# A change to a kernel

A Trainium2 kernel in Tile. Each change is traced through the code before it is run; then its result is given, and at the end why.

## The inputs

From the reference program:

~~~python
kernel_name = 'mk_flamingo_gated_d2_seqx_r4_040c79'
~~~

The reference program's inputs, by name, type and shape:

~~~text
x: float32 [2, 1024, 256]
ctx_768: float32 [2, 154, 192]
g_xattn: float32 [2]
g_ffn: float32 [2]
L0_xattn_Wq: float32 [256, 1024]
L0_xattn_Wk: float32 [192, 1024]
L0_xattn_Wv: float32 [192, 1024]
L0_xattn_Wo: float32 [1024, 256]
L0_xattn_bo: float32 [256]
L0_ffn_W1: float32 [8, 256, 1024]
L0_ffn_b1: float32 [8, 1024]
L0_ffn_W2: float32 [8, 512, 256]
L0_ffn_b2: float32 [8, 256]
L0_ffn_Wr: float32 [256, 8]
L0_ffn_br: float32 [8]
L1_xattn_Wq: float32 [256, 1024]
L1_xattn_Wk: float32 [192, 1024]
L1_xattn_Wv: float32 [192, 1024]
L1_xattn_Wout: float32 [1024, 256]
L1_xattn_bout: float32 [256]
L1_ffn_cn_w1: float32 [256, 256]
L1_ffn_cn_b1: float32 [256]
L1_ffn_cn_w2: float32 [256, 128]
L1_ffn_cn_b2: float32 [128]
L1_ffn_cn_w3: float32 [128, 64]
L1_ffn_cn_b3: float32 [64]
L1_ffn_cn_w4: float32 [64, 1]
L1_ffn_cn_b4: float32 [1]
L1_ffn_gc_w1: float32 [256, 128]
L1_ffn_gc_b1: float32 [128]
L1_ffn_gc_w2: float32 [128, 64]
L1_ffn_gc_b2: float32 [64]
L1_ffn_gc_w3: float32 [64, 1]
L1_ffn_gc_b3: float32 [1]
L1_ffn_adaptive_range: float32 [1]
~~~

## The kernel

This version passes the check below. Parts that the changes do not touch are left out, as marked.

~~~python
import math
from contextlib import ExitStack
import numpy as np
import concourse.bacc as _bacc
import concourse.bass as bass
import concourse.tile as _tile
from concourse import mybir
from concourse._compat import with_exitstack
from concourse.bass_utils import run_bass_kernel_spmd
F32 = mybir.dt.float32
F16 = mybir.dt.float16
I32 = mybir.dt.int32
U32 = mybir.dt.uint32
AF = mybir.ActivationFunctionType
ALU = mybir.AluOpType
AX = mybir.AxisListType
PSUM = bass.MemoryType.PSUM
DRAM = bass.MemoryType.DRAM
P = 128
D = 256
NTOK = 2048
NT = NTOK // P
NB = 2
KEYS = 308
UNITS = 8
UPAD = 320
NCH = UNITS * UPAD // P
EPS = 1e-5
NE = 8
HID = 512
MT = 2 * NTOK // P + NE - 1
FGAP = 3
QTR = UNITS // 2
SX = 16.0
SW = 64.0
SP = 4096.0
SU = 64.0
class Ordered:
    def __init__(self, tc, engine):
        self.tc, self.engine = tc, engine
    def __getattr__(self, name):
        f = getattr(self.engine, name)
        def call(*a, **k):
            ins = f(*a, **k)
            self.tc.keep_in_program_order(ins)
            return ins
        return call
class Engines:
    def __init__(self, tc):
        nc = tc.nc
        self.vector = Ordered(tc, nc.vector)
        self.scalar = Ordered(tc, nc.scalar)
        self.gpsimd = Ordered(tc, nc.gpsimd)
        self.tensor = Ordered(tc, nc.tensor)
        self.sync = nc.sync
class Plan:
    def __init__(self):
        self.slots, self.now, self.count = {}, -1, 0
    def at(self, slot, rank, f, *a):
        assert slot >= self.now
        self.slots.setdefault(slot, []).append((rank, self.count, f, a))
        self.count += 1
    def run(self):
        while self.slots:
            self.now += 1
            todo = self.slots.get(self.now, [])
            while todo:
                todo.sort(key=lambda e: e[:2])
                rank, _, f, a = todo.pop(0)
                f(*a)
            self.slots.pop(self.now, None)
class Kern:
    def __init__(self, ctx, tc, ins, out):
        self.ctx, self.tc, self.ins, self.out = ctx, tc, ins, out
        self.nc = self.pinned = Engines(tc)
    def free_order(self, on):
        self.nc = self.tc.nc if on else self.pinned
    def split_steps(self, hi, lo, src, scale, act=True):
        nc = self.nc
        def high():
            if act:
                nc.scalar.activation(hi, src, AF.Copy, scale=scale)
            else:
                nc.vector.tensor_scalar_mul(hi, src, scale)
        def low():
            nc.vector.scalar_tensor_tensor(lo, src, scale, hi, ALU.mult, ALU.subtract)
        return high, low
    def split(self, *a, **k):
        for f in self.split_steps(*a, **k):
            f()
    def mm3(self, ps, a, b, first=True, last=True):
        mm = self.nc.tensor.matmul
        mm(ps, a[0], b[0], start=first, stop=False)
        mm(ps, a[0], b[1], start=False, stop=False)
        mm(ps, a[1], b[0], start=False, stop=last)
    def consts(self):
        nc, tc, ins = self.nc, self.tc, self.ins
        cp = self.cp = self.ctx.enter_context(tc.tile_pool(name="const", bufs=1))
        self.nhalf = cp.tile([P, 1], F32, name="nhalf")
        nc.gpsimd.memset(self.nhalf, -0.5)
        g = cp.tile([P, 4], F32, name="gates")
        nc.sync.dma_start(g[:, 0:2], ins["g_xattn"].broadcast_to([P, 2]))
        nc.sync.dma_start(g[:, 2:4], ins["g_ffn"].broadcast_to([P, 2]))
        self.tg = cp.tile([P, 4], F32, name="tgates")
        nc.scalar.activation(self.tg, g, AF.Tanh)
        self.tgu = cp.tile([P, 2], F32, name="tgu")
        nc.vector.tensor_scalar_mul(self.tgu, self.tg[:, 0:2], SU / (SX * SW))
    def layernorm(self, pool, xt, hl):
        nc = self.nc
        st = pool.tile([P, 6], F32, name="ln_st")
        mv = pool.tile([P, 2], F32, name="ln_mv")
        rs = pool.tile([P, 1], F32, name="ln_rs")
        xn = pool.tile([P, D], F32, name="ln_xn")
        def moments():
            nc.vector.bn_stats(st, xt)
            nc.vector.bn_aggr(mv, st)
            nc.gpsimd.tensor_scalar(rs, mv[:, 1:2], EPS, 1.0 / (SX * SX), ALU.add, ALU.mult)
            nc.gpsimd.tensor_tensor(rs, rs, self.nhalf, ALU.pow)
        def scale():
            nc.vector.tensor_scalar(xn, xt, mv[:, 0:1], rs, ALU.subtract, ALU.mult)
        def high():
            nc.scalar.copy(hl[:, 0:D], xn)
        def low():
            nc.gpsimd.tensor_tensor(hl[:, D : 2 * D], xn, hl[:, 0:D], ALU.subtract)
        return moments, scale, high, low
    def load_ctx(self, wpool):
        nc, pool = self.nc, self.cp
        cT = self.ins["ctxT"]
        a = wpool.tile([P, KEYS], F32, name="ctx_a")
        b = wpool.tile([P, KEYS], F32, name="ctx_b")
        nc.sync.dma_start(a, cT[0:P])
        nc.sync.dma_start(b[0:64], cT[P:192])
        nc.sync.dma_start(b[64:128], cT[P:192])
        self.c1 = [pool.tile([P, KEYS], F16, name=f"c1_{i}") for i in range(2)]
        self.c2 = [pool.tile([P, KEYS], F16, name=f"c2_{i}") for i in range(2)]
        self.split(self.c1[0], self.c1[1], a, SX)
        self.split(self.c2[0], self.c2[1], b, SX)
    def ctx_weight(self, pool, w, pair):
        nc = self.nc
        s = slice(pair * D, (pair + 1) * D)
        a = pool.tile([P, D], F32, name="cw_a", bufs=2)
        b = pool.tile([P, D], F32, name="cw_b", bufs=2)
# ... lines 143 to 145 left out
        hi = pool.tile([P, D], F16, name="cw_hi", bufs=2)
        lo = pool.tile([P, D], F16, name="cw_lo", bufs=2)
        st = pool.tile([P, D], F16, name="cw_st", bufs=2)
        def convert():
            self.split(hi, lo, a, SW, act=False)
            nc.vector.tensor_scalar_mul(st, b, SW)
            nc.vector.scalar_tensor_tensor(st[64:128], b[64:128], SW, st[64:128], ALU.mult, ALU.subtract)
        return (hi, lo, st), convert
    def ctx_project(self, ps, w, i):
        mm = self.nc.tensor.matmul
        hi, lo, st = w
        s = slice(i * P, (i + 1) * P)
        o = ps[:, :KEYS]
        mm(o, hi[:, s], self.c1[0], start=True, stop=False)
        mm(o, hi[:, s], self.c1[1], start=False, stop=False)
        mm(o, lo[:, s], self.c1[0], start=False, stop=False)
        mm(o, st[:, s], self.c2[0], start=False, stop=False)
        mm(o, st[0:64, s], self.c2[1][0:64], start=False, stop=True)
    def place(self, dst, ps, u):
        sc = SX / (SX * SW)
        if len(dst) == 1:
            hi, lo = dst[0]
            self.split(hi[:, u, :KEYS], lo[:, u, :KEYS], ps[:, :KEYS], sc)
            return
        for b in range(2):
            hi, lo = dst[b]
            for h in range(2):
                r = slice(h * 64, h * 64 + 64)
                k = slice(h * 154, h * 154 + 154)
                self.split(hi[r, u, k], lo[r, u, k], ps[r, b * 154 : (b + 1) * 154], sc)
    def k_pair(self, layer, KT, pair, wpool, psp):
        w, convert = self.ctx_weight(wpool, self.ins[f"L{layer}_Wk"], pair)
        convert()
        for i in range(2):
            ps = psp.tile([P, 512], F32, name="ps_q")
            self.ctx_project(ps, w, i)
            self.place(KT, ps, 2 * pair + i)
    def v_pair(self, layer, VT, pair, wpool, psp):
        pool, name = psp
        pss = []
        w = {}
        def load():
            w["w"], convert = self.ctx_weight(wpool, self.ins[f"L{layer}_Wv"], pair)
            convert()
        def project():
            for i in range(2):
                ps = pool.tile([P, 512], F32, name=name)
                self.ctx_project(ps, w["w"], i)
                pss.append(ps)
        def evacuate():
            for i in range(2):
                self.place(VT, pss[i], i)
        return load, project, evacuate
    def wo_pair(self, layer, pair, wpool):
        nc = self.nc
        wo = wpool.tile([P, 2, D], F32, name="wo", bufs=2)
        nc.sync.dma_start(
            wo, self.ins[f"L{layer}_Wo"][pair * D : (pair + 1) * D].rearrange("(u p) d -> p u d", p=P)
        )
        wos = [wpool.tile([P, 2, D], F16, name=f"wo_{i}", bufs=2) for i in range(2)]
        self.split(wos[0], wos[1], wo, SW, act=False)
        return wos
    def u_pair(self, layer, U, VT, wos, pair, psp, name):
# ... lines 209 to 211 left out
        for cc, n in ((0, 2), (2, 1), (3, 2)):
            ps = psp.tile([P, 512], F32, name=name)
# ... lines 214 to 226 left out
    def load_wq(self, layer, pool, wpool):
        nc = self.nc
        ws = [pool.tile([P, 2, 1024], F16, name=f"wq_{i}") for i in range(2)]
        for c in range(4):
            s = slice(c * D, (c + 1) * D)
            w = wpool.tile([P, 2, D], F32, name="wq", bufs=2)
            nc.sync.dma_start(w, self.ins[f"L{layer}_Wq"][:, s].rearrange("(k p) d -> p k d", p=P))
            self.split(ws[0][:, :, s], ws[1][:, :, s], w, SW)
        return ws
    def attention(self, layer, KT, U, wq, bo, load_x, get_x, put_x, pools, extra=(), late=None):
        nc = self.nc
        nb = len(KT)
        G = 2 if layer == 0 else 1
# ... lines 240 to 243 left out
        Pb = [[pool.tile([P, UNITS, UPAD], F16, name=f"P{i}_{j}", bufs=1) for j in range(2)] for i in range(2)]
# ... lines 245 to 249 left out
        at = plan.at
        def prepare(t):
            blk, i = divmod(t, nblk)
            if i == 0:
                xTs[blk] = pool.tile([P, 4, nblk * P], F16, name="xT", bufs=2)
            xt = xs[t] = get_x(t)
            hl = xp.tile([P, 2 * D], F16, name="xhl")
            steps = self.layernorm(xp, xt, hl)
            def turn():
                steps[3]()
                nc.gpsimd.tensor_tensor(xt, xt, bo, ALU.add)
                nc.sync.dma_start(xTs[blk][:, :, i * P : (i + 1) * P], hl, transpose=True)
            return (*steps[:3], turn)
        def project(blk, up):
            if up == 0:
                qs[blk] = [pool.tile([P, UNITS, nblk * P], F16, name=f"q{i}", bufs=2) for i in range(2)]
            xT, q = xTs[blk], qs[blk]
            ps = psp.tile([P, 512], F32, name="ps_q")
            for j in range(2):
                u = 2 * up + j
                for k in range(2):
                    self.mm3(
                        ps[:, j * D : (j + 1) * D],
                        [w[:, k, u * P : (u + 1) * P] for w in wq],
                        [xT[:, k, :], xT[:, 2 + k, :]],
                        first=k == 0,
                        last=k == 1,
# ... lines 277 to 279 left out
        def scores(t, g):
# ... lines 281 to 283 left out
            if g == 0:
                Es[t] = (
                    pool.tile([P, UNITS, KEYS], F32, name="E", bufs=2),
                    pool.tile([P, UNITS * G], F32, name="nm", bufs=2),
                    pool.tile([P, UNITS * G], F32, name="sm", bufs=2),
                    pool.tile([P, UNITS * G], F32, name="rc", bufs=2),
                )
            pss_t[t, g] = ps = pss.tile([P, 2, 512], F32, name="ps_s")
# ... lines 292 to 294 left out
        def maxima(t, g):
            nm, ps = Es[t][1], pss_t[t, g]
            hs = slice(g * 2 * G, (g + 1) * 2 * G)
            nc.vector.tensor_reduce(
                nm[:, hs],
                ps[:, :, :KEYS].rearrange("p u (g k) -> p u g k", g=G),
                AX.X,
                ALU.max,
                negate=True,
            )
            nc.vector.tensor_scalar_mul(nm[:, hs], nm[:, hs], c)
        def exponent(t, g):
            E, nm, sm, rc = Es[t]
            ps = pss_t.pop((t, g))
            for j in range(2):
                for h in range(G):
                    i = (2 * g + j) * G + h
                    nc.scalar.activation(
                        E[:, 2 * g + j, h * keys : (h + 1) * keys],
                        ps[:, j, h * keys : (h + 1) * keys],
                        AF.Exp,
                        bias=nm[:, i : i + 1],
                        scale=c,
                        accum_out=sm[:, i : i + 1],
                    )
        def normalize(t, h):
            E, nm, sm, rc = Es[t]
            us = slice(4 * h, 4 * h + 4)
            hs = slice(4 * h * G, (4 * h + 4) * G)
            nc.vector.reciprocal(rc[:, hs], sm[:, hs])
            nc.vector.tensor_scalar_mul(rc[:, hs], rc[:, hs], SP)
            Ev = E[:, us, :].rearrange("p u (g k) -> p (u g) k", g=G)
            nc.gpsimd.tensor_tensor(Ev, Ev, rc[:, hs].unsqueeze(2).broadcast_to([P, 4 * G, keys]), ALU.mult)
        def high(t, h):
            us = slice(4 * h, 4 * h + 4)
            f = nc.vector.tensor_copy if h else nc.scalar.copy
            f(Pb[t % 2][0][:, us, :KEYS], Es[t][0][:, us, :])
        def low(t, h):
            E, Pt = Es[t][0], Pb[t % 2]
            us = slice(4 * h, 4 * h + 4)
            e = nc.gpsimd if h else nc.vector
            e.tensor_tensor(Pt[1][:, us, :KEYS], E[:, us, :], Pt[0][:, us, :KEYS], ALU.subtract)
        def turn_p(t, h):
            Pt = Pb[t % 2]
            if h == 0:
                PTs[t] = [late().tile([P, NCH, P], F16, name=f"PT{i}", bufs=2) for i in range(2)]
            us = slice(4 * h, 4 * h + 4)
            cs = slice(h * NCH // 2, (h + 1) * NCH // 2)
            for i in range(2):
                nc.sync.dma_start(
                    PTs[t][i][:, cs, :], Pt[i][:, us, :].rearrange("p u k -> p (u k)"), transpose=True
                )
        def weighted(t, g):
            b = t // (NT // NB) if nb == 2 else 0
            PT = PTs[t]
            if g == 0:
                pos[t] = pso.tile([P, 512], F32, name="ps_o")
            po = pos[t]
            for ch in range(5 * g, 5 * g + 5):
                self.mm3(
                    po[:, :D],
                    [a[:, ch, :] for a in PT],
                    [a[:, ch, :] for a in U[b]],
                    first=ch == 0,
                    last=ch == NCH - 1,
                )
            if g == 3:
                self.side = po[:, D:]
        front = 5
        def begin(t, slot):
            steps = prepare(t)
            steps[0]()
            at(slot + 2, 4, steps[1])
            at(slot + 3, 4, steps[2])
            at(slot + 4, 6, steps[3])
        def finish(t, slot):
            for d, rank, f in put_x(t, pos.pop(t)[:, :D], xs.pop(t)) or ():
                at(slot + d, rank, f)
        def start_q(blk, up, slot):
            hi, lo = project(blk, up)
            at(slot + 1, 4, hi)
            at(slot + 2, 4, lo)
        for t in range(NT):
            s = 4 * t
            for g in range(4):
                at(s + g, 1, scores, t, g)
                at(s + g, 5, maxima, t, g)
                at(s + g + 1, 0, exponent, t, g)
                at(s + 8 + g, 2, weighted, t, g)
            for h in range(2):
                e = s + 2 * h + 2
                at(e, 6, normalize, t, h)
                at(e + 2, 4, high, t, h)
                at(e + 3, 4, low, t, h)
                if late and e + 3 <= 7:
                    at(7, 11, turn_p, t, h)
                else:
                    at(e + 3, 7, turn_p, t, h)
            at(s + 12, 4, finish, t, s + 12)
            if t % nblk == 0 and t + nblk < NT:
                for up in range(4):
                    at(s + 2 * up + 1, 3, start_q, t // nblk + 1, up, s + 2 * up + 1)
            if t + front < NT:
                at(s, 7, begin, t + front, s)
            if t + front + 2 < NT:
                at(s, 6, load_x, t + front + 2)
        for t in range(min(front + 2, NT)):
            load_x(t)
        for t in range(4):
            for f in prepare(t):
                f()
        yield
        at(1, 7, begin, 4, 1)
        for up in range(QTR):
            for f in project(0, up):
                f()
        for slot, rank, f in extra:
            at(slot, rank, f)
        plan.run()
        yield
    def gated_bias(self, name, gate, pool):
        nc = self.nc
        b = pool.tile([P, D], F32, name=f"gb_{name}")
        nc.sync.dma_start(b, self.ins[name].broadcast_to([P, D]))
        nc.vector.tensor_scalar_mul(b, b, self.tg[:, gate : gate + 1])
        return b
    def layer0_attention(self, x_in, x_out, xsd, w1d, W2, right):
        nc, tc = self.nc, self.tc
        with ExitStack() as es:
            pool = lambda n, b=1, s=es, **k: s.enter_context(tc.tile_pool(name=n, bufs=b, **k))
            psp = pool("a0_psq", 2, space=PSUM)
            pss = pool("a0_pss", 2, space=PSUM)
            pso = pool("a0_pso", 2, space=PSUM)
            kb = ExitStack()
            k0 = pool("a0_kb0", s=kb, side="right")
            k1 = pool("a0_kb1")
            xp = pool("a0_x", 2)
            wk = pool("a0_work")
            tmp = ExitStack()
            wp = pool("a0_w", s=tmp)
            self.load_ctx(wp)
            KT = [[p.tile([P, UNITS, KEYS], F16, name=f"KT{b}_{i}") for i in range(2)] for b, p in enumerate((k0, k1))]
            U = [[p.tile([P, NCH, D], F16, name=f"U{b}_{i}") for i in range(2)] for b, p in enumerate((k0, k1))]
            VT = [
                [[wp.tile([P, 2, UPAD], F16, name=f"VT{r}{b}_{i}") for i in range(2)] for b in range(2)] for r in range(2)
            ]
            for hl in KT:
                for t in hl:
                    nc.gpsimd.memset(t, 0.0)
            xin = {}
            def load_x(t):
                xin[t] = xp.tile([P, D], F32, name="xin", bufs=12)
                nc.sync.dma_start(xin[t], x_in[t * P : (t + 1) * P, :])
            def put_x(t, ps, xb):
                xo = xp.tile([P, D], F32, name="xo")
                nc.vector.scalar_tensor_tensor(xo, ps, 1.0 / (SP * SU), xb, ALU.mult, ALU.add)
                nc.sync.dma_start(x_out[t * P : (t + 1) * P, :], xo)
                return self.route_tile(t, xp, pso, xo, xsd)
            extra = []
            wos = {}
            for p in range(QTR):
                load, project, evacuate = self.v_pair(0, VT[p % 2], p, wp, (pso, "ps_o"))
                def up(p=p):
                    for b in range(2):
                        self.u_pair(0, U[b], VT[p % 2][b], wos[p], p, pso, "ps_o")
                extra += [
                    (p, 4, load),
                    (p, 4, lambda p=p: wos.__setitem__(p, self.wo_pair(0, p, wp))),
                    (p + 1, 3, project),
                    (p + 1, 5, evacuate),
                    (p + 2, 3, up),
                ]
            extra.append((7, 9, tmp.close))
            st = {}
            def open_stage():
                st["p"] = pool("a0_stage")
                st["pt"] = pool("a0_pt")
            extra.append((7, 10, open_stage))
            def w1_steps(i):
                e, k, half = i // 4, i // 2 % 2, i % 2
                cols = slice(half * HID, (half + 1) * HID)
                T = {}
                def load():
                    T["w"] = st["p"].tile([P, HID], F32, name="raw", bufs=3)
                    nc.sync.dma_start(T["w"], self.ins["L0_W1"][e, k * P : (k + 1) * P, cols])
                    T["h"] = [st["p"].tile([P, HID], F16, name=f"w1_{j}", bufs=2) for j in range(2)]
                def store():
                    for j in range(2):
                        nc.sync.dma_start(w1d[j, e, k, :, cols], T["h"][j])
                low = lambda: self.split_steps(*T["h"], T["w"], SW)[1]()
                high = lambda: self.split_steps(*T["h"], T["w"], SW)[0]()
                return load, high, low, store
            for i in range(4 * NE):
                load, high, low, store = w1_steps(i)
                s = 8 + i
                extra += [(s, 8, load), (s + 2, 4, high), (s + 3, 4, low), (s + 3, 8, store)]
            def w2_steps(i):
                e, k = i // 2, slice(i % 2 * 2, i % 2 * 2 + 2)
                T = {}
                def load():
                    T["w"] = st["p"].tile([P, 2, D], F32, name="raw", bufs=3)
                    nc.sync.dma_start(
                        T["w"],
                        self.ins["L0_W2"][e, k.start * P : k.stop * P].rearrange("(k p) d -> p k d", p=P),
                    )
                low = lambda: self.split_steps(W2[0][:, e, k], W2[1][:, e, k], T["w"], SW)[1]()
                high = lambda: self.split_steps(W2[0][:, e, k], W2[1][:, e, k], T["w"], SW)[0]()
                return load, high, low
            def swap():
                kb.close()
                p = pool("w2", s=right, side="right", reuse_waits="tile")
                W2[:] = [p.tile([P, NE, HID // P, D], F16, name=f"W2_{i}") for i in range(2)]
            last = 4 * (NT // NB - 1) + 8 + 3
            extra.append((last, 9, swap))
            for i in range(2 * NE):
                load, high, low = w2_steps(i)
                s = last + 3 + i
                extra += [(s, 8, load), (s + 2, 4, high), (s + 3, 4, low)]
            bo = self.gated_bias("L0_bo", 0, k1)
            steps = self.attention(
                0, KT, U, (wq := []), bo, load_x, xin.pop, put_x, (wk, xp, psp, pss, pso), extra, lambda: st["pt"]
            )
            next(steps)
            for r in VT:
                for b in r:
                    for t in b:
                        nc.gpsimd.memset(t, 0.0)
            for p in range(QTR):
                self.k_pair(0, KT, p, wp, psp)
            wq += self.load_wq(0, k1, wp)
            next(steps)
    def context1(self, KT, VT, wpool, psp):
        nc = self.nc
        for t in VT:
            nc.gpsimd.memset(t[:, :, KEYS:], 0.0)
        for p in range(QTR):
            self.k_pair(1, [KT], p, wpool, psp)
        for p in range(QTR):
            for f in self.v_pair(1, [[t[:, 2 * p : 2 * p + 2] for t in VT]], p, wpool, (psp, "ps_q")):
                f()
    def layer1_attention(self, x1d, ysd, KT, VT, x3, o, sums):
        nc, tc = self.nc, self.tc
        with ExitStack() as es:
            pool = lambda n, b=1, s=es, **k: s.enter_context(tc.tile_pool(name=n, bufs=b, **k))
            psp = pool("a1_psq", 2, space=PSUM)
            pss = pool("a1_pss", 2, space=PSUM)
            pso = pool("a1_pso", 2, space=PSUM)
            kp = pool("a1_k")
            xp = pool("a1_x", 2)
            wk = pool("a1_work")
            bo = self.gated_bias("L1_bo", 1, kp)
            tmp = ExitStack()
            wp = pool("a1_w", s=tmp)
            st = {}
            def open_pt():
                tmp.close()
                st["pt"] = pool("a1_pt")
            xin = {}
            def load_x(t):
                x1 = xp.tile([P, D], F32, name="x1", bufs=7)
                nc.sync.dma_start(x1, x1d[t * P : (t + 1) * P, :])
                xin[t] = [x1]
                for k in range(2):
                    y = xp.tile([P, D], F32, name=f"yg{k}", bufs=7)
                    c = k * NT + t
                    nc.gpsimd.indirect_dma_start(
                        y, None, ysd, bass.IndirectOffsetOnAxis(self.slot[:, c : c + 1], 0)
                    )
                    xin[t].append(y)
            def get_x(t):
                x, *ys = xin.pop(t)
                for k, y in enumerate(ys):
                    xn = x3[:, t, :] if k else xp.tile([P, D], F32, name="xc")
                    nc.vector.scalar_tensor_tensor(xn, y, self.gate[:, k, t : t + 1], x, ALU.mult, ALU.add)
                    x = xn
                return x
            def put_x(t, ps, xb):
                nc.vector.scalar_tensor_tensor(x3[:, t, :], ps, 1.0 / (SP * SU), xb, ALU.mult, ALU.add)
                return self.ffn_tile(t, xp, pso, x3[:, t, :], o, sums)
            U = [kp.tile([P, NCH, D], F16, name=f"U1_{i}") for i in range(2)]
            wq = []
            steps = self.attention(
                1, [KT], [U], wq, bo, load_x, get_x, put_x, (wk, xp, psp, pss, pso), [(3, 0, open_pt)], lambda: st["pt"]
            )
            self.free_order(True)
            for p in range(QTR):
                wos = self.wo_pair(1, p, wp)
                self.u_pair(1, U, [t[:, 2 * p : 2 * p + 2] for t in VT], wos, p, pso, "ps_o")
            wq += self.load_wq(1, kp, wp)
            self.free_order(False)
            next(steps)
            next(steps)
    def moe_consts(self):
        nc, cp = self.nc, self.cp
        self.iota = cp.tile([P, P], F32, name="iota")
        nc.sync.dma_start(self.iota, self.ins["c_iota"])
        self.tok = cp.tile([P, NT], F32, name="tok")
        nc.sync.dma_start(self.tok, self.ins["c_tok"])
        self.tri = cp.tile([P, P], F16, name="tri")
        nc.sync.dma_start(self.tri, self.ins["c_tri"])
        self.tri8 = cp.tile([P, NE, NE], F32, name="tri8")
        nc.sync.dma_start(self.tri8, self.ins["c_tri8"])
        self.ones = cp.tile([P, P], F16, name="ones")
        nc.gpsimd.memset(self.ones, 1.0)
        self.br = cp.tile([P, NE], F32, name="br")
        nc.sync.dma_start(self.br, self.ins["L0_br"].broadcast_to([P, NE]))
        wr = cp.tile([P, 2, NE], F32, name="wr")
        nc.sync.dma_start(wr, self.ins["L0_Wr"].rearrange("(k p) e -> p k e", p=P))
        self.wr = [cp.tile([P, 2, NE], F16, name=f"wr{i}") for i in range(2)]
        self.split(self.wr[0], self.wr[1], wr, SW)
        self.logits = cp.tile([P, NT, NE], F32, name="logits")
        self.top = cp.tile([P, NT, NE], F32, name="top")
        self.topi = cp.tile([P, NT, NE], U32, name="topi")
    def side_ps(self, t, pso):
        return self.side if t + 2 < NT else pso.tile([P, 512], F32, name="ps_o")[:, D:]
    def route_tile(self, t, pool, pso, xt, xsd):
        nc = self.nc
        hl = pool.tile([P, 2 * D], F16, name="rhl")
        xT = pool.tile([P, 4, P], F16, name="rxT")
        steps = self.layernorm(pool, xt, hl)
        ps_l = {}
        def turn():
            steps[3]()
            nc.sync.dma_start(xsd[t * P : (t + 1) * P, :], hl)
            nc.sync.dma_start(xT, hl, transpose=True)
        def logits():
            ps = ps_l[0] = self.side_ps(t, pso)
            n = 0
            for k in range(2):
                for i in range(2):
                    for j in range(2):
                        nc.tensor.matmul(
                            ps[:, :NE], xT[:, 2 * i + k, :], self.wr[j][:, k, :], start=n == 0, stop=n == 7
                        )
                        n += 1
        def largest():
            ps = ps_l[0]
            lg = self.logits[:, t, :]
            nc.vector.scalar_tensor_tensor(lg, ps[:, :NE], 1.0 / (SX * SW), self.br, ALU.mult, ALU.add)
            nc.vector.max(self.top[:, t, :], lg)
            nc.vector.max_index(self.topi[:, t, :], self.top[:, t, :], lg)
        return tuple(zip((1, 3, 4, 5, 7, 8), (4, 4, 4, 6, 3, 4), (*steps[:3], turn, logits, largest)))
    def route(self, pool, psp):
        nc, cp = self.tc.nc, self.cp
        V = nc.vector
        st = lambda n, shape, dt=F32: pool.tile(shape, dt, name=n)
        idx = st("r_idx", [P, 2, NT])
        V.tensor_copy(idx, self.topi[:, :, 0:2].rearrange("p t k -> p k t"))
        iota8 = self.iota[:, :NE]
        oh = st("r_oh", [P, 2, NT, NE])
        for k in range(2):
            V.tensor_tensor(
                oh[:, k],
                idx[:, k, :].unsqueeze(2).broadcast_to([P, NT, NE]),
                iota8.unsqueeze(1).broadcast_to([P, NT, NE]),
                ALU.is_equal,
            )
        M = st("r_M", [P, NT * NE], F16)
        V.tensor_tensor(M, oh[:, 0].rearrange("p t e -> p (t e)"), oh[:, 1].rearrange("p t e -> p (t e)"), ALU.add)
        ps = psp.tile([P, 512], F32, name="ps_q")
        nc.tensor.matmul(ps[:, : NT * NE], self.tri, M, start=True, stop=False)
        for s in range(1, NT):
            nc.tensor.matmul(
                ps[:, s * NE : NT * NE], self.ones, M[:, : (NT - s) * NE], start=False, stop=s == NT - 1
            )
        pc = psp.tile([P, 512], F32, name="ps_q")
        for t in range(NT):
            nc.tensor.matmul(
                pc[:, :NE], self.ones, M[:, t * NE : (t + 1) * NE], start=t == 0, stop=t == NT - 1
            )
        cnt = st("r_cnt", [P, NE])
        V.tensor_copy(cnt, pc[:, :NE])
        cmp = st("r_cmp", [P, NE, NT])
        c128 = st("r_c128", [P, NT])
        V.tensor_scalar_mul(c128, self.iota[:, :NT], float(P))
        V.tensor_tensor(
            cmp,
            cnt.unsqueeze(2).broadcast_to([P, NE, NT]),
            c128.unsqueeze(1).broadcast_to([P, NE, NT]),
            ALU.is_gt,
        )
        tiles = st("r_tiles", [P, NE])
        V.tensor_reduce(tiles, cmp, AX.X, ALU.add)
        cum = st("r_cum", [P, NE, NE])
        V.tensor_tensor(cum, tiles.unsqueeze(1).broadcast_to([P, NE, NE]), self.tri8, ALU.mult)
        end = st("r_end", [P, NE])
        V.tensor_reduce(end, cum, AX.X, ALU.add)
        beg = st("r_beg", [P, NE])
        V.tensor_tensor(beg, end, tiles, ALU.subtract)
        ecmp = st("r_ecmp", [P, MT, NE])
        V.tensor_tensor(
            ecmp,
            end.unsqueeze(1).broadcast_to([P, MT, NE]),
            self.iota[:, :MT].unsqueeze(2).broadcast_to([P, MT, NE]),
            ALU.is_le,
        )
        ef = st("r_ef", [P, MT])
        V.tensor_reduce(ef, ecmp, AX.X, ALU.add)
        V.tensor_scalar_min(ef, ef, float(NE - 1))
        self.expert = cp.tile([P, MT], I32, name="expert")
        V.tensor_copy(self.expert, ef)
        pos = st("r_pos", [P, NT, NE])
        V.scalar_tensor_tensor(
            pos,
            beg.unsqueeze(1).broadcast_to([P, NT, NE]),
            float(P),
            ps[:, : NT * NE].rearrange("p (t e) -> p t e", e=NE),
            ALU.mult,
            ALU.add,
        )
        sel = st("r_sel", [P, 2, NT, NE])
        for k in range(2):
            V.tensor_tensor(sel[:, k], oh[:, k], pos, ALU.mult)
        slot = st("r_slot", [P, 2 * NT])
        V.tensor_reduce(slot, sel.rearrange("p k t e -> p (k t) e"), AX.X, ALU.add)
        self.slot = cp.tile([P, 2 * NT], I32, name="slot")
        V.tensor_copy(self.slot, slot)
        hi_i = st("r_hi_i", [P, 2 * NT], I32)
        V.tensor_single_scalar(hi_i, self.slot, 7, ALU.logical_shift_right)
        hi_f = st("r_hi_f", [P, 2 * NT])
        V.tensor_copy(hi_f, hi_i)
        lo_f = st("r_lo_f", [P, 2 * NT])
        V.scalar_tensor_tensor(lo_f, hi_f, -float(P), slot, ALU.mult, ALU.add)
        pi = psp.tile([P, 512], F32, name="ps_q")
        for c in range(2 * NT):
            row = pool.tile([P, P], F16, name="r_row", bufs=3)
            V.tensor_scalar(row, self.iota, lo_f[:, c : c + 1], None, ALU.is_equal)
            col = pool.tile([P, MT], F16, name="r_col", bufs=3)
            V.tensor_scalar(
                col,
                self.iota[:, :MT],
                hi_f[:, c : c + 1],
                self.tok[:, c % NT : c % NT + 1],
                ALU.is_equal,
                ALU.mult,
            )
            nc.tensor.matmul(pi[:, :MT], row, col, start=c == 0, stop=c == 2 * NT - 1)
        self.source = cp.tile([P, MT], I32, name="source")
        V.tensor_copy(self.source, pi[:, :MT])
        d = st("r_d", [P, NT])
        V.tensor_tensor(d, self.top[:, :, 1], self.top[:, :, 0], ALU.subtract)
        nc.scalar.activation(d, d, AF.Exp)
        s1 = st("r_s1", [P, NT])
        V.tensor_scalar_add(s1, d, 1.0)
        V.reciprocal(s1, s1)
        self.gate = cp.tile([P, 2, NT], F32, name="gate")
        g = self.tg[:, 2:3]
        V.tensor_scalar(self.gate[:, 0, :], s1, g, 1.0 / (SX * SW), ALU.mult, ALU.mult)
        V.tensor_tensor(self.gate[:, 1, :], self.gate[:, 0, :], d, ALU.mult)
    def load_biases(self, pool, wpool, psp):
        nc = self.nc
        sel = wpool.tile([NE, NE, P], F16, name="sel")
        nc.sync.dma_start(sel, self.ins["c_sel"])
        outs = []
        for n, width in (("b1", 2 * HID), ("b2", D)):
            raw = wpool.tile([NE, width], F32, name=f"{n}raw")
            nc.sync.dma_start(raw, self.ins[f"L0_{n}"])
            hl = [wpool.tile([NE, width], F16, name=f"{n}_{i}") for i in range(2)]
            self.split(hl[0], hl[1], raw, SW)
            b = pool.tile([P, NE, width], F32, name=n)
            flat = b.rearrange("p e h -> p (e h)")
            w = min(width, 512)
            for c in range(NE * width // 512):
                ps = psp.tile([P, 512], F32, name="ps_q")
                for i in range(512 // w):
                    e, s = divmod(c * 512 + i * w, width)
                    for j in range(2):
                        nc.tensor.matmul(
                            ps[:, i * w : (i + 1) * w], sel[:, e, :], hl[j][:, s : s + w], start=j == 0, stop=j == 1
                        )
                nc.scalar.activation(flat[:, c * 512 : (c + 1) * 512], ps, AF.Copy, scale=SX)
            outs.append(b)
        return outs
    def experts(self, pool, psh, psy, weights, xsd, ysd):
        nc = self.nc
        W1, W2, b1, b2 = weights
        ET = mybir.EngineType
        why = "the expert index is clamped to 0..7 when it is made"
        def row(w, e, *rest):
            return w[(slice(None), bass.ds(e, 1), *rest)].rearrange("p o f -> p (o f)")
        live = {}
        def fetch(j):
            xg = pool.tile([P, 2 * D], F16, name="xg", bufs=3)
            nc.gpsimd.indirect_dma_start(
                xg, None, xsd, bass.IndirectOffsetOnAxis(self.source[:, j : j + 1], 0)
            )
            live[j] = {"xg": xg}
        def turn(j):
            L = live[j]
            L["xT"] = pool.tile([P, 4, P], F16, name="xgT", bufs=3)
            nc.sync.dma_start(L["xT"], L["xg"], transpose=True)
        def hidden(j):
            L = live[j]
            e = L["e"] = self.tc.nc.values_load(
                self.expert[0:1, j : j + 1],
                engines=[ET.PE, ET.DVE],
                min_val=0,
                max_val=NE - 1,
                skip_runtime_bounds_check_because=why,
            )
            xT = L["xT"]
            for half in range(2):
                ps = L[half] = psh.tile([P, HID], F32, name=f"ps_h{half}")
                s = slice(half * HID, (half + 1) * HID)
                for k in range(2):
                    self.mm3(
                        ps,
                        [xT[:, k, :], xT[:, 2 + k, :]],
                        [row(w, e, k, s) for w in W1],
                        first=k == 0,
                        last=k == 1,
                    )
        def gate(j):
            L = live[j]
            a = pool.tile([P, HID], F32, name="m_a", bufs=2)
            nc.vector.tensor_tensor(a, L[0], row(b1, L["e"], slice(0, HID)), ALU.add)
            sl = pool.tile([P, HID], F32, name="m_s", bufs=2)
            nc.scalar.activation(sl, a, AF.Silu, scale=1.0 / (SX * SW))
            g = L["g"] = pool.tile([P, HID], F32, name="m_g", bufs=2)
            nc.vector.tensor_tensor(g, L[1], row(b1, L["e"], slice(HID, 2 * HID)), ALU.add)
            nc.gpsimd.tensor_tensor(g, g, sl, ALU.mult)
        def high(j):
            L = live[j]
            hl = L["hl"] = pool.tile([P, 2, HID], F16, name="m_hl", bufs=2)
            nc.scalar.activation(hl[:, 0], L["g"], AF.Copy, scale=SX / (SX * SW))
        def low(j):
            L = live[j]
            hl = L["hl"]
            nc.vector.scalar_tensor_tensor(hl[:, 1], L["g"], SX / (SX * SW), hl[:, 0], ALU.mult, ALU.subtract)
            L["aT"] = pool.tile([P, 8, P], F16, name="m_aT", bufs=2)
            nc.sync.dma_start(L["aT"], hl.rearrange("p i h -> p (i h)"), transpose=True)
        def output(j):
            L = live[j]
            ps = L["y"] = psy.tile([P, 512], F32, name="ps_y")
            for k in range(4):
                self.mm3(
                    ps[:, :D],
                    [L["aT"][:, k, :], L["aT"][:, 4 + k, :]],
                    [row(w, L["e"], k, slice(0, D)) for w in W2],
                    first=k == 0,
                    last=k == 3,
                )
        def store(j):
            L = live.pop(j)
            y = pool.tile([P, D], F32, name="m_y", bufs=3)
            nc.vector.tensor_tensor(y, L["y"][:, :D], row(b2, L["e"], slice(0, D)), ALU.add)
            nc.sync.dma_start(ysd[j * P : (j + 1) * P, :], y)
        steps = (
            (turn, 2),
            (high, -2),
            (gate, -1),
            (fetch, 3),
            (low, -2),
            (store, -4),
            (hidden, 0),
            (output, -3),
# ... lines 851 to 855 left out
    def ffn_consts(self, pool, wpool):
        nc, ins = self.tc.nc, self.ins
        self.cn = {}
        w = wpool.tile([P, 2, 256], F32, name="cnr_w1")
        nc.sync.dma_start(w, ins["cn_w1"].rearrange("(k p) m -> p k m", p=P))
        self.cn["w1"] = [pool.tile([P, 2, 256], F16, name=f"cn_w1_{i}") for i in range(2)]
        self.split(*self.cn["w1"], w, SW)
        for n, kt, m in (("w2", 2, 128), ("w3", 1, 64)):
            self.cn[n] = pool.tile([P, kt, m], F32, name=f"cn_{n}")
            nc.sync.dma_start(self.cn[n], ins[f"cn_{n}"].rearrange("(k p) m -> p k m", p=P))
        w = wpool.tile([64, 1], F32, name="cnr_w4")
        nc.sync.dma_start(w, ins["cn_w4"])
        self.cn["w4"] = pool.tile([64, P], F32, name="cn_w4")
        nc.vector.tensor_copy(self.cn["w4"], w.broadcast_to([64, P]))
        self.gc = {}
        for n, kt, m in (("w1", 2, 128), ("w2", 1, 64)):
            self.gc[n] = pool.tile([P, kt, m], F32, name=f"gc_{n}")
            nc.sync.dma_start(self.gc[n], ins[f"gc_{n}"].rearrange("(k p) m -> p k m", p=P))
        w = wpool.tile([64, 1], F32, name="gcr_w3")
        nc.sync.dma_start(w, ins["gc_w3"])
        self.gc["w3"] = pool.tile([64, P], F32, name="gc_w3")
        nc.vector.tensor_copy(self.gc["w3"], w.broadcast_to([64, P]))
        for d, pre, cols in ((self.cn, "cn", (("b1", 2), ("b2", 1), ("b3", 0))), (self.gc, "gc", (("b1", 1), ("b2", 0)))):
            for n, k in cols:
                r = P if k else 64
                d[n] = pool.tile([r, max(k, 1)], F32, name=f"{pre}_{n}")
                nc.sync.dma_start(d[n], ins[f"{pre}_{n}"].rearrange("(k p) o -> p (k o)", p=r))
        for d, n, src in ((self.cn, "b4", "cn_b4"), (self.gc, "b3", "gc_b3")):
            d[n] = pool.tile([P, 1], F32, name=src)
            nc.sync.dma_start(d[n], ins[src].broadcast_to([P, 1]))
            nc.vector.tensor_scalar_mul(d[n], d[n], 0.5)
        self.sgn = pool.tile([P, 1], F32, name="sgn")
        nc.sync.dma_start(self.sgn, ins["c_sgn"])
        ar = pool.tile([P, 1], F32, name="ar")
        nc.sync.dma_start(ar, ins["adaptive_range"].broadcast_to([P, 1]))
        self.sar = pool.tile([P, 1], F32, name="sar")
        nc.vector.tensor_tensor(self.sar, ar, self.sgn, ALU.mult)
        self.slope = pool.tile([P, 1], F32, name="slope")
        nc.vector.tensor_scalar_mul(self.slope, self.sar, 0.3)
        self.ident = pool.tile([P, P], F32, name="ident")
        nc.sync.dma_start(self.ident, ins["c_ident"])
    def global_net(self, pool, psp, sums, A):
        nc, gc = self.nc, self.gc
        tile = lambda n, c=1: pool.tile([P, c], F32, name=n)
        m, h1, h2, th = tile("gc_m", 2), tile("gc_h1"), tile("gc_h2"), tile("gc_th")
        def mean():
            nc.vector.tensor_reduce(m, sums, AX.X, ALU.add)
            nc.vector.tensor_scalar_mul(m, m, 2.0 / (NTOK * SX))
        def first():
            ps = psp.tile([P, 512], F32, name="ps_f")
            for k in range(2):
                nc.tensor.matmul(ps[:, :1], gc["w1"][:, k, :], m[:, k : k + 1], start=k == 0, stop=k == 1)
            nc.scalar.activation(h1, ps[:, :1], AF.Gelu, bias=gc["b1"])
        def second():
            ps = psp.tile([P, 512], F32, name="ps_f")
            nc.tensor.matmul(ps[:64, :1], gc["w2"][:, 0, :], h1, start=True, stop=True)
            nc.scalar.activation(h2[:64], ps[:64, :1], AF.Gelu, bias=gc["b2"])
        def third():
            ps = psp.tile([P, 512], F32, name="ps_f")
            nc.tensor.matmul(ps[:, :1], gc["w3"], h2[:64], start=True, stop=True)
            nc.scalar.activation(th, ps[:, :1], AF.Tanh, bias=gc["b3"], scale=0.5)
        def finish():
            nc.vector.tensor_scalar_mul(th, th, 0.7)
            nc.vector.tensor_tensor(A, th, self.sar, ALU.mult)
            nc.vector.scalar_tensor_tensor(A, self.sgn, 0.1, A, ALU.mult, ALU.add)
        return mean, first, second, third, finish
    def ffn_tile(self, t, pool, pso, xt, o, sums):
        nc = self.nc
        st = pool.tile([P, 6], F32, name="f_st")
        mv = pool.tile([P, 2], F32, name="f_mv")
        rs = pool.tile([P, 1], F32, name="f_rs")
        xn = pool.tile([P, D], F32, name="f_xn")
        ps_t = {}
        def moments():
            nc.vector.bn_stats(st, xt)
            nc.vector.bn_aggr(mv, st)
            nc.gpsimd.tensor_scalar(rs, mv[:, 1:2], EPS, 1.0 / (SX * SX), ALU.add, ALU.mult)
            nc.gpsimd.tensor_tensor(rs, rs, self.nhalf, ALU.pow)
        def scale():
            nc.vector.tensor_scalar(xn, xt, mv[:, 0:1], rs, ALU.subtract, ALU.mult)
        def turn():
            ps = ps_t[0] = self.side_ps(t, pso)
            for k in range(2):
                nc.tensor.transpose(ps[:, k * P : (k + 1) * P], xn[:, k * P : (k + 1) * P], self.ident)
        def keep():
            blk, i = divmod(t, 4)
            for k in range(2):
                nc.scalar.activation(
                    o[blk][k][:, i * P : (i + 1) * P],
                    ps_t[0][:, k * P : (k + 1) * P],
                    AF.Copy,
                    accum_out=sums[:, k, t : t + 1],
                )
        return (1, 4, moments), (3, 4, scale), (7, 3, turn), (8, 4, keep)
    def ffn_cycle(self, pool, psp, o, A):
# ... lines 951 to 953 left out
        tile16 = lambda n: pool.tile([P, 512], F16, name=n)
        tile32 = lambda n, **k: pool.tile([P, 512], F32, name=n, **k)
        V = nc.vector
        def o_high():
            s["o"] = [(tile16(f"f_oh{k}"), tile16(f"f_ol{k}")) for k in range(2)]
            nc.scalar.copy(s["o"][0][0], o[0])
            V.tensor_copy(s["o"][1][0], o[1])
        def o_low():
            for k in range(2):
                V.tensor_tensor(s["o"][k][1], o[k], s["o"][k][0], ALU.subtract)
        def l1():
            s["p1"] = []
            for m in range(2):
                ps = psp.tile([P, 512], F32, name="ps_f")
                for k, xk in enumerate(s["o"]):
                    self.mm3(
                        ps, [t[:, k, m * P : (m + 1) * P] for t in cn["w1"]], xk, first=k == 0, last=k == 1
                    )
                s["p1"].append(ps)
        def g1():
            s["h1"] = [tile32(f"f_a{m}") for m in range(2)]
            for m in range(2):
                nc.scalar.activation(s["h1"][m], s["p1"][m], AF.Gelu, bias=cn["b1"][:, m : m + 1], scale=sc)
        def l2():
            ps = s["p2"] = psp.tile([P, 512], F32, name="ps_f")
            for k in range(2):
                nc.tensor.matmul(ps, cn["w2"][:, k, :], s["h1"][k], start=k == 0, stop=k == 1)
        def g2():
            s["h2"] = tile32("f_b")
            nc.scalar.activation(s["h2"], s["p2"], AF.Gelu, bias=cn["b2"])
        def l3():
            ps = s["p3"] = psp.tile([P, 512], F32, name="ps_f")
            nc.tensor.matmul(ps[:64], cn["w3"][:, 0, :], s["h2"], start=True, stop=True)
        def g3():
            s["h3"] = tile32("f_c")
            nc.scalar.activation(s["h3"][:64], s["p3"][:64], AF.Gelu, bias=cn["b3"])
        def l4():
            ps = s["p4"] = psp.tile([P, 512], F32, name="ps_f")
            nc.tensor.matmul(ps, cn["w4"], s["h3"][:64], start=True, stop=True)
        def g4():
            s["th"] = tile32("f_th")
            nc.scalar.activation(s["th"], s["p4"], AF.Tanh, bias=cn["b4"], scale=0.5)
        def c0():
            s["cs"] = tile32("f_cs")
            V.tensor_scalar(s["cs"], s["th"], self.slope, A(), ALU.mult, ALU.add)
            s["d"] = [tile32(f"f_d{k}") for k in range(2)]
            for k in range(2):
                nc.gpsimd.tensor_tensor(s["d"][k], s["cs"], o[1 - k], ALU.mult)
        def c1():
            new = [tile32(f"f_o{k}", bufs=5) for k in range(2)]
            for k in range(2):
                V.tensor_tensor(new[k], o[k], s["d"][k], ALU.subtract if k else ALU.add)
            o[:] = new
        return o_high, o_low, l1, g1, l2, g2, l3, g3, l4, g4, c0, c1
    def ffn(self, pool, psp, o, sums, x3, out):
        nc = self.nc
        NBK = NTOK // 512
        A = {}
        gsteps = {}
        for b in range(NB):
            A[b] = pool.tile([P, 1], F32, name=f"gc_A{b}", bufs=1)
            gsteps[b] = self.global_net(pool, psp, sums[:, :, 8 * b : 8 * b + 8], A[b])
        g = pool.tile([P, 1], F32, name="f_g")
        nc.vector.tensor_scalar_mul(g, self.tg[:, 3:4], 1.0 / SX)
        def final(b, i):
            def f():
                ps = psp.tile([P, 512], F32, name="ps_f")
                for k in range(2):
                    nc.tensor.transpose(ps[:, k * P : (k + 1) * P], o[b][k][:, i * P : (i + 1) * P], self.ident)
                t = 4 * b + i
                y = pool.tile([P, D], F32, name="f_y", bufs=4)
                nc.vector.scalar_tensor_tensor(y, ps[:, :D], g, x3[:, t, :], ALU.mult, ALU.add)
                nc.sync.dma_start(out[t * P : (t + 1) * P, :], y)
            return f
# ... lines 1028 to 1035 left out
        live = {}
# ... lines 1037 to 1049 left out
def kernel_body(ctx, tc, ins, out):
# ... lines 1051 to 1053 left out
    dp = ctx.enter_context(tc.tile_pool(name="dram", bufs=1, space=DRAM))
    x1d = dp.tile([NTOK, D], F32, name="x1d")
    xsd = dp.tile([NTOK, 2 * D], F16, name="xsd")
    ysd = dp.tile([MT * P, D], F32, name="ysd")
    w1d = dp.tile([2, NE, 2, P, 2 * HID], F16, name="w1d")
    W2 = []
    right = ExitStack()
    k.layer0_attention(ins["x"], x1d, xsd, w1d, W2, right)
    k1p = ctx.enter_context(tc.tile_pool(name="k1", bufs=1, reuse_waits="tile"))
    KT = [k1p.tile([P, UNITS, KEYS], F16, name=f"KT1_{i}") for i in range(2)]
    VT = [k1p.tile([P, UNITS, UPAD], F16, name=f"VT1_{i}") for i in range(2)]
    with ExitStack() as es:
        pool = lambda n, b=1, s=es, **a: s.enter_context(tc.tile_pool(name=n, bufs=b, **a))
        wpool = pool("moe_w", reuse_waits="tile")
        W1 = [wpool.tile([P, NE, 2, 2 * HID], F16, name=f"W1_{i}") for i in range(2)]
        with ExitStack() as es2:
# ... lines 1070 to 1072 left out
            psg = pool("psg", 4, s=es2, space=PSUM)
            k.free_order(True)
            k.route(rp, psr)
            for i in range(2):
                for e in range(0, NE, 2):
                    tc.nc.sync.dma_start(
                        W1[i][:, e : e + 2].rearrange("p e k h -> p (e k) h"),
                        w1d[i, e : e + 2].rearrange("e k p h -> p (e k) h"),
                    )
            b1, b2 = k.load_biases(wpool, gp, psg)
# ... lines 1083 to 1088 left out
    x3 = k.cp.tile([P, NT, D], F32, name="x3")
    sums = k.cp.tile([P, 2, NT], F32, name="f_sums")
    with ExitStack() as es:
        pool = lambda n, b=1, **a: es.enter_context(tc.tile_pool(name=n, bufs=b, **a))
        cpool = pool("ffn_c")
        with tc.tile_pool(name="ffn_raw", bufs=1) as wp:
            k.ffn_consts(cpool, wp)
        o = [[cpool.tile([P, 512], F32, name=f"f_o{b}_{i}") for i in range(2)] for b in range(4)]
# ... lines 1097 to 1099 left out
def const_inputs():
    p = np.arange(P)
    return {
        "c_iota": np.tile(p.astype(np.float32), (P, 1)),
        "c_ident": np.eye(P, dtype=np.float32),
        "c_sgn": np.where(p < 64, 1.0, -1.0).astype(np.float32)[:, None],
        "c_tok": (p[:, None] + P * np.arange(NT)[None, :]).astype(np.float32),
        "c_sel": np.ascontiguousarray(np.broadcast_to(np.eye(NE, dtype=np.float16)[:, :, None], (NE, NE, P))),
        "c_tri": (p[:, None] < p[None, :]).astype(np.float16),
        "c_tri8": np.tile((np.arange(NE)[None, :] <= np.arange(NE)[:, None]).astype(np.float32), (P, 1, 1)),
    }
def kernel(x, ctx_768, g_xattn, g_ffn, **w):
# ... lines 1112 to 1137 left out
    ins = {
        n: nc.dram_tensor(f"in_{n}_dram", v.shape, mybir.dt.from_np(v.dtype), kind="ExternalInput").ap()
        for n, v in arrays.items()
    }
    out = nc.dram_tensor("out_0_dram", (NTOK, D), F32, kind="ExternalOutput").ap()
# ... lines 1143 to 1148 left out
~~~

## The check

Each version is built for the chip and then run in the instruction-level simulator with its race detector on. The run must end, and the outputs must be finite and agree with the reference within bounds. A version can fail by a data race, a semaphore race, a deadlock, NaN or inf, wrong values, a read of memory that it has not written, or a refusal by the build. The simulator fills memory that was never written with NaN and refuses most reads of bytes that still belong to an earlier tile. Tile gives a tile its slot at its first write; tiles of one tag take their slots in the order in which the code first writes them, while other ready work may be reordered; a deadlock over slots is found when the kernel is built.

## Change 1, to the kernel above

~~~diff
--- before.py
+++ after.py
@@ -476,24 +476,24 @@
                 T = {}
                 def load():
                     T["w"] = st["p"].tile([P, HID], F32, name="raw", bufs=3)
-                    nc.sync.dma_start(T["w"], self.ins["L0_W1"][e, k * P : (k + 1) * P, cols])
+                    nc.scalar.dma_start(T["w"], self.ins["L0_W1"][e, k * P : (k + 1) * P, cols])
                     T["h"] = [st["p"].tile([P, HID], F16, name=f"w1_{j}", bufs=2) for j in range(2)]
                 def store():
                     for j in range(2):
-                        nc.sync.dma_start(w1d[j, e, k, :, cols], T["h"][j])
+                        nc.scalar.dma_start(w1d[j, e, k, :, cols], T["h"][j])
                 low = lambda: self.split_steps(*T["h"], T["w"], SW)[1]()
                 high = lambda: self.split_steps(*T["h"], T["w"], SW)[0]()
                 return load, high, low, store
             for i in range(4 * NE):
                 load, high, low, store = w1_steps(i)
                 s = 8 + i
-                extra += [(s, 8, load), (s + 2, 4, high), (s + 3, 4, low), (s + 3, 8, store)]
+                extra += [(s, 8, load), (s + 2, 4, high), (s + 3, 4, low), (s + 4, 8, store)]
             def w2_steps(i):
                 e, k = i // 2, slice(i % 2 * 2, i % 2 * 2 + 2)
                 T = {}
                 def load():
                     T["w"] = st["p"].tile([P, 2, D], F32, name="raw", bufs=3)
-                    nc.sync.dma_start(
+                    nc.scalar.dma_start(
                         T["w"],
                         self.ins["L0_W2"][e, k.start * P : k.stop * P].rearrange("(k p) d -> p k d", p=P),
                     )
@@ -615,8 +615,8 @@
         ps_l = {}
         def turn():
             steps[3]()
+            nc.sync.dma_start(xT, hl, transpose=True)
             nc.sync.dma_start(xsd[t * P : (t + 1) * P, :], hl)
-            nc.sync.dma_start(xT, hl, transpose=True)
         def logits():
             ps = ps_l[0] = self.side_ps(t, pso)
             n = 0
~~~

### Trace

1. The hunks, in order.
 - `w1_steps.load`: the DMA into `T["w"]` (tag `raw`, bufs=3, [128,512] F32) moves from the `nc.sync` queue to `nc.scalar`. Here `nc` is `self.nc`, the pinned `Engines`, so `nc.scalar` is an `Ordered` wrapper.
 - `w1_steps.store`: two DMAs from `w1_0`, `w1_1` (bufs=2, F16) to `w1d` move likewise.
 - The store goes from slot s+3 to s+4, rank 8.
 - `w2_steps.load`: the DMA into `raw` moves to `nc.scalar`.
 - `route_tile.turn`: the transpose into `xT` is now issued before the store of `hl` to `xsd`.

2. Is `nc.scalar.dma_start` legal? The Trainium skill's DMA page gives plain DMAs from ACT as HWDGE. F32 to F32 and F16 to F16 involve no cast. Only the transposes need care, and they all stay on `nc.sync`, so one transposing stream remains. Legal.

3. What does the wrapper add? `Ordered.__getattr__` calls `f`, then `tc.keep_in_program_order(ins)`. `Engines.sync` is unwrapped; `scalar` is wrapped. So these DMAs now hold their written place in the ACT stream. `load` and `store` are called in `layer0_attention`, where `self.nc` was captured as `nc` at entry, pinned. `dma_start` must return an instruction for the wrapper; `nc.gpsimd.indirect_dma_start` passes through the same wrapper in `load_x` of layer 1, and the documented `.then_inc` on `dma_start` shows a returned instruction. Closed as to form.

4. Does a pinned ACT DMA deadlock over slots of `raw`? Weight i: load at 8+i rank 8, high at 10+i rank 4 (ACT, or a mix: `split_steps` default act=True, so ACT activation), low at 11+i rank 4 (DVE), store at 12+i rank 8.
 - i=0: load slot 8, high 10, low 11. i=1: 9, 11, 12. i=2: 10, 12, 13. i=3: load at slot 11 rank 8, needs the release of i=0, whose last reader is low at slot 11 rank 4.
 - That low precedes the load in written order. It is on DVE and needs high(0), on ACT at slot 10, ahead of the load in ACT order. The ACT load waits for work written earlier only. No cycle.
 - Middle trip i=16: load slot 24 needs low(13), slot 24 rank 4. Same shape.

5. Does the store delay break the `w1_j` slots, bufs=2? First write of `h` is at high (hi) and low (lo), not at `tile()`.
 - `w1_0`: high(0) slot 10, high(1) slot 11, high(2) slot 12 rank 4. high(2) needs slot 0 released, after store(0), now at slot 12 rank 8.
 - So high(2), an ACT instruction pinned at slot 12 rank 4, waits for store(0), which is written later in slot 12, at rank 8, and is now itself pinned on ACT behind high(2).
 - Before the change store(0) was at slot 11 rank 8, ahead of high(2) at slot 12 rank 4.

6. Check those numbers. s = 8+i. store(0): 8+4 = 12, rank 8. high(2): s=10, 10+2 = 12, rank 4. `Plan.run` sorts a slot by `(rank, count)`, so rank 4 runs first. `extra` is put in by `at(slot, rank, f)` unchanged. Thus the code writes high(2) before store(0).
 - The readers of tile `w1_0` of i=0: low(0) reads `hi` at slot 11, and store(0) at slot 12 rank 8. The release depends on all accessors, store(0) included.

7. Could the tile be given a third slot? `bufs=2` for `name=f"w1_{j}"`, and the `tile()` calls at loads use the tag by name. Tiles 0 and 1 hold both slots when high(2) asks for one. Tile 2's first write waits for a release that depends on store(0). On ACT, `keep_in_program_order` holds store(0) after high(2). Cycle: high(2) waits for the slot, the slot for store(0), store(0) for high(2).

8. Would an unpinned store have escaped? On `nc.sync` store(0) could issue ahead of high(2), as ready work may be reordered. The wrapper on `scalar` removes that freedom. The move to s+4 and the pinned queue together close the loop.

9. For `w1_1`: low(2) at slot 13 rank 4 needs store(0) at slot 12 rank 8, which is earlier; no cycle there by itself.

10. `w2_steps`: loads from slot last+3 = 42 on; last = 4·7+11 = 39. load(3) at 45 needs low(0) at 45 rank 4, earlier. i=0 to 2 need the final W1 tiles: i=31 has low at 42 rank 4, before the load at 42 rank 8. Closed.

11. `turn` swap: both DMAs read `hl` after `steps[3]`; they write `xT` and `xsd`, which are distinct. `logits` reads `xT` under Tile's dependencies. Harmless.

12. The forecast is that high(2) can never get its `w1_0` slot: the build should report a slot deadlock at plan slot 12, on any schedule. No other place changed fails earlier. What remains uncertain is only how strictly the pin covers a DMA on the ACT queue.

Verdict before the run: it deadlocks (chance of passing: 6 in 100).

### Result

The version deadlocked.

~~~text
DeadlockException: Deadlock detected!
Tile xin_2080 (needed by I-2081, InstDMACopy from kernel.py::447) is waiting for a slot of tag 'xin' (without tag= or offset=, a tile's tag is its name) of pool 'a0_x' (bufs=12); all of that tag's slots are held by xin_1159, xin_1370, xin_1597, xin_164, xin_166, xin_168, xin_170, xin_172, xin_174, xin_1839, xin_513, xin_960.
Tile w1_0_1267 (needed by I-1363, InstActivation from kernel.py::44) is waiting for a slot of tag 'w1_0' (without tag= or offset=, a tile's tag is its name) of pool 'a0_stage' (bufs=2); all of that tag's slots are held by w1_0_1175, w1_0_1228.
Tile ps_s_1454 (needed by I-1455, InstMatmult from kernel.py::44) is waiting for a slot of tag 'ps_s' (without tag= or offset=, a tile's tag is its name) of pool 'a0_pss' (bufs=2); all of that tag's slots are held by ps_s_1329, ps_s_1395.
If the tiles on a line above must be live at the same time, raise bufs= for their tag or give some of them another tag.
  line 1143, in kernel: with _tile.TileContext(nc) as tc:
~~~

## Trying a fix

Steps 5 to 7 found it. w1_0_1267 is high(2)'s tile, wanted by I-1363; w1_0_1175 and w1_0_1228 belong to loads 0 and 1. The xin and ps_s lines follow from ACT's stop. A repair must write store(0) before high(2); rank 3 does so inside slot s + 4.

~~~diff
--- before.py
+++ after.py
@@ -488,5 +488,5 @@
                 load, high, low, store = w1_steps(i)
                 s = 8 + i
-                extra += [(s, 8, load), (s + 2, 4, high), (s + 3, 4, low), (s + 4, 8, store)]
+                extra += [(s, 8, load), (s + 2, 4, high), (s + 3, 4, low), (s + 4, 3, store)]
             def w2_steps(i):
                 e, k = i // 2, slice(i % 2 * 2, i % 2 * 2 + 2)
~~~

At slot 12 the pinned ACT stream now holds store(0) at rank 3, then high(2) at rank 4. store(0) needs only high(0) and low(0), from slots 10 and 11, so both w1 tags keep two buffers and no SBUF is added. The scalar queue and the later slot stay. raw loads wait only for earlier lows. The remaining risk is a second fault hidden behind the deadlock, perhaps among the moved DMAs. Chance of passing: 88 in 100.

The patched version passed the check.

The run confirms that the deadlock is gone and no second fault shows in the simulator; the patched version was not run on a chip. The patch cures the fault, keeps the scalar queue and slot s + 4, and gives up the store's place at rank 8. "raw loads wait only for earlier lows" is too narrow: the highs read `raw` too, and are also written earlier. "A repair must write store(0) before high(2)" is too strict: by the same count a third buffer for the `w1_0` tag would also break this cycle, at the cost of SBUF; that was not run. The transpose swap was not tested alone.

## Why change 1 failed

A tag's next first write must not be written ahead of the release it needs when both stand on one engine kept in program order. The rule comes from `keep_in_program_order(ins)`, `Plan.run`'s sort by rank and `bufs=2`. Before the change the store was written at s+3, rank 8, ahead of that `high`, and went through the unwrapped `nc.sync`.

On a chip. The build stops while the instructions are being ordered, so no program exists and nothing reaches a chip.

The trace in hindsight. Steps 5 to 7 decided it, and their numbers hold when recounted, as do last = 39 and the W2 loads from 42 in step 10.

The patched version keeps the scalar-queue DMAs, so it bears out steps 2 and 3 on legality and the wrapper, and steps 4, 10 and 11 on the `raw` tag and the swapped transpose, though no run tested these alone. Step 8's view that an unpinned store at s+4 would escape was not run. Step 3 rested in part on left-out lines: that `load_x` of layer 1 goes through the wrapper likely depends on lines 1083 to 1088, since `k.free_order(True)` is printed before them and no `free_order(False)` is printed between it and the entry to `layer1_attention`, where the `nc` that `load_x` uses is captured.

To carry over. When a DMA moves onto an engine whose instructions are kept in program order, compare by slot and rank the write that needs a tag's next buffer with the DMA that frees it: with bufs=2 and the stores written in tile order, as here, the store of tile i must be written before the first write of tile i+2 on that engine.
